# A change to a kernel

A Trainium2 kernel in raw Bass. Each change is traced through the code before it is run; then its result is given, and at the end why.

## The inputs

The reference program's inputs, by name, type and shape:

~~~text
dense_ctx: float32 [512, 16]
ids: int32 [512, 26]
tbl_0: float32 [12500, 32]
tbl_1: float32 [12500, 32]
tbl_2: float32 [1000, 32]
tbl_3: float32 [125000, 32]
tbl_4: float32 [12500, 32]
tbl_5: float32 [125000, 32]
tbl_6: float32 [1000, 32]
tbl_7: float32 [1000, 32]
tbl_8: float32 [12500, 32]
tbl_9: float32 [1000, 32]
tbl_10: float32 [1250, 32]
tbl_11: float32 [12500, 32]
tbl_12: float32 [125000, 32]
tbl_13: float32 [125000, 32]
tbl_14: float32 [1250, 32]
tbl_15: float32 [125000, 32]
tbl_16: float32 [1000, 32]
tbl_17: float32 [12500, 32]
tbl_18: float32 [1250, 32]
tbl_19: float32 [125000, 32]
tbl_20: float32 [12500, 32]
tbl_21: float32 [1250, 32]
tbl_22: float32 [125000, 32]
tbl_23: float32 [1250, 32]
tbl_24: float32 [1250, 32]
tbl_25: float32 [1250, 32]
W_top1: float32 [272, 512]
b_top1: float32 [512]
W_top2: float32 [512, 256]
b_top2: float32 [256]
W_top3: float32 [256, 1]
L0_rec_W1: float32 [128, 26, 26]
L0_rec_b1: float32 [128]
L0_rec_W2: float32 [128, 128, 26]
L0_rec_b2: float32 [128]
~~~

## The kernel

This version passes the check below.

~~~python
from contextlib import ExitStack
import concourse.bass as bass
from concourse import mybir
F32 = mybir.dt.float32
I32 = mybir.dt.int32
ALU = mybir.AluOpType
ACT = mybir.ActivationFunctionType
P = 128
EMB = 32
FIELDS = 26
HALF = FIELDS // 2
SHIFTS = HALF // 2 + 1
WRAP = SHIFTS - 1
HPAIR = HALF * SHIFTS
PAIRS = 2 * HPAIR + 1
C1 = PAIRS - P
ONE = FIELDS
JW = FIELDS + 1
H = 128
BATCH = 512
TILES = BATCH // P
QUADS = 4
GROUPS = P // QUADS
GSTEP = 4
STEPS = GROUPS // GSTEP
NSTEP = GSTEP * QUADS
COL_A = P + 96
COL_B = COL_A + HALF + WRAP
PCOLS = COL_B + HALF + WRAP
M1 = 96 + HALF
PARTS = [(0, 13, COL_A), (13, 20, COL_B), (20, 26, COL_B + 7)]
D_CTX = 16
N_TOP1 = 512
N_TOP2 = 256
MT1 = N_TOP1 // P
MT2 = N_TOP2 // P
def dlrm_tower(nc, dense_ctx, ids, tables, W_top1, b_top1, W_top2, b_top2, W_top3, W1, b1, W2, b2, out):
    with ExitStack() as ctx:
        def sb(name, shape, dt=F32):
            return ctx.enter_context(nc.sbuf_tensor(name, shape, dt))
        def sem(name):
            return ctx.enter_context(nc.semaphore(name))
        w1 = sb("w1", [P, FIELDS, FIELDS])
        w2 = sb("w2", [P, H, FIELDS])
        wt1 = sb("wt1", [P, 2, N_TOP1])
        wt1c = sb("wt1c", [D_CTX, N_TOP1])
        wt2 = sb("wt2", [P, MT1, N_TOP2])
        vec = sb("vec", [10, P])
        dctx = sb("dctx", [P, TILES, D_CTX])
        ident = sb("ident", [P, P])
        ones = sb("ones", [P, P])
        vecT = sb("vecT", [P, 10])
        b2x32 = sb("b2x32", [P, 1])
        dctxT = sb("dctxT", [D_CTX, BATCH])
        w2t = sb("w2t", [P, FIELDS, H])
        w1ab = sb("w1ab", [P, HALF, HALF])
        w1s = sb("w1s", [P, PAIRS])
        ct = [sb(f"ct{s}", [P, HALF, HALF, HALF]) for s in range(2)]
        cross = sb("cross", [P, FIELDS, PAIRS])
        v0 = sb("v0", [P, FIELDS, H])
        v1 = sb("v1", [P, HALF, H])
        w1sT0 = sb("w1sT0", [P, H])
        w1sT1 = sb("w1sT1", [64, H])
        wabT = sb("wabT", [P, HALF, H])
        idx = [sb(f"idx{i}", [P, FIELDS], I32) for i in range(2)]
        rows = sb("rows", [P, FIELDS, EMB])
        prod = sb("prod", [P, GROUPS, PCOLS])
        diag = sb("diag", [P, GROUPS, JW, QUADS])
        t0 = sb("t0", [P, JW, P])
        t1 = sb("t1", [P, HALF + 1, P])
        gram = sb("gram", [P, HALF, P])
        z = [sb(f"z{i}", [P, P]) for i in range(2)]
        zc = sb("zc", [D_CTX, P])
        h1 = sb("h1", [P, MT1, P])
        h2 = sb("h2", [P, MT2, P])
        y = sb("y", [1, BATCH])
        bank = [ctx.enter_context(nc.psum_tensor(f"bank{i}", [P, 512], F32)) for i in range(8)]
        MOM = [(bank[0], bank[1]), (bank[2], bank[3])]
        Z1, Z2, L1, L2 = bank[4], bank[5], bank[6], bank[7]
        SETUP_BANKS = 6
        s_w1, s_w2, s_vec, s_ctx, s_wt = (sem(n) for n in ("s_w1", "s_w2", "s_vec", "s_ctx", "s_wt"))
        s_idx = [sem(f"s_idx{i}") for i in range(2)]
        s_got = [sem(f"s_got{i}") for i in range(3)]
        s_ident = sem("s_ident")
        s_pad = sem("s_pad")
        s_dv = sem("s_dv")
        s_w1s = sem("s_w1s")
        s_cross = sem("s_cross")
        s_su = sem("s_su")
        s_sf = sem("s_sf")
        s_turn = [sem(f"s_turn{i}") for i in range(3)]
        s_dup = sem("s_dup")
        s_diag = sem("s_diag")
        s_pa = sem("s_pa")
        s_pb = sem("s_pb")
        s_mom = sem("s_mom")
        s_e1 = sem("s_e1")
        s_e0 = sem("s_e0")
        s_eg = sem("s_eg")
        s_z = sem("s_z")
        s_zs = sem("s_zs")
        s_zc = sem("s_zc")
        s_l1 = sem("s_l1")
        s_h1 = sem("s_h1")
        s_l2 = sem("s_l2")
        s_h2 = sem("s_h2")
        s_l3 = sem("s_l3")
        s_y = sem("s_y")
        s_out = sem("s_out")
        s_go = sem("s_go")
        setup = [("vec", 0, 1), ("ctx", 0, TILES)]
        setup += [("w2t", j, min(4, FIELDS - j)) for j in range(0, FIELDS, 4)]
        setup += [("ctA", x, min(3, HALF - x)) for x in range(0, HALF, 3)]
        setup += [("ctB", x, min(3, HALF - x)) for x in range(0, HALF, 3)]
        setup += [("wabT", x, min(4, HALF - x)) for x in range(0, HALF, 4)]
        setup += [("w1sT", 0, 2)]
        setup += [("v0", j, min(4, FIELDS - j)) for j in range(0, FIELDS, 4)]
        setup += [("v1", j, min(4, FIELDS - j)) for j in range(0, FIELDS, 4)]
        where = {}
        for q, (kind, first, n) in enumerate(setup):
            where[kind, first] = q + 1
        done = {kind: where[kind, first] for kind, first, n in setup}
        block = ctx.enter_context(nc.Block())
        @block.sync
        def _(sp):
            ids_v = ids.rearrange("(t p) f -> t p f", p=P)
            for i in range(2):
                sp.dma_start(idx[i][:], ids_v[i]).then_inc(s_idx[i], 16)
            sp.dma_start(w2[:], W2).then_inc(s_w2, 16)
            sp.dma_start(w1[:], W1).then_inc(s_w1, 16)
            sp.dma_start(wt1[:], W_top1[0:2 * H, :].rearrange("(c p) n -> p c n", p=P)).then_inc(s_wt, 16)
            sp.dma_start(wt1c[:], W_top1[2 * H:2 * H + D_CTX, :]).then_inc(s_wt, 16)
            sp.dma_start(wt2[:], W_top2.rearrange("(c p) n -> p c n", p=P)).then_inc(s_wt, 16)
            for i in range(2):
                for part, (f0, f1, _) in enumerate(PARTS):
                    sp.wait_ge(s_got[part], 16 * (f1 - f0) * (i + 1))
                sp.dma_start(idx[i][:], ids_v[2 + i]).then_inc(s_idx[i], 16)
            sp.wait_ge(s_y, TILES)
            sp.dma_start(out.rearrange("(o b) c -> o (b c)", o=1), y[:]).then_inc(s_out, 16)
            sp.wait_ge(s_out, 16)
        @block.gpsimd
        def _(pool):
            nc.gpsimd.memset(ones[:], 1.0).then_inc(s_ident, 1)
            pool.wait_ge(s_ident, 1)
            nc.gpsimd.affine_select(out=ident[:], in_=ones[:], compare_op=ALU.is_equal, fill=0.0, base=0,
                                    pattern=[[-1, P]], channel_multiplier=1).then_inc(s_ident, 1)
            with nc.gpsimd.Fori(0, TILES // 2) as u:
                for i in range(2):
                    pool.wait_ge(s_idx[i], u * 16 + 16)
                    for part, (f0, f1, _) in enumerate(PARTS):
                        pool.wait_ge(s_turn[part], u * 2 + i + 1)
                        pool.sem_inc(s_go, 1)
                        for f in range(f0, f1):
                            pool.indirect_dma_start(
                                rows[:, f, :], None, tables[f],
                                bass.IndirectOffsetOnAxis(ap=idx[i][:, f:f + 1], axis=0)).then_inc(s_got[part], 16)
        @block.tensor
        def _(pe):
            pe.sem_inc(s_mom, STEPS)
            pe.sem_inc(s_z, 1)
            pe.sem_inc(s_l1, 1)
            pe.wait_ge(s_ident, 2)
            for q, (kind, x0, n) in enumerate(setup):
                ps = bank[q % SETUP_BANKS]
                if q >= SETUP_BANKS:
                    pe.wait_ge(s_sf, q - SETUP_BANKS + 1)
                if kind == "vec":
                    pe.wait_ge(s_vec, 80)
                    mm = nc.tensor.transpose(ps[:, 0:10], vec[:], ident[0:10, 0:10])
                elif kind == "ctx":
                    pe.wait_ge(s_ctx, 16)
                    for i in range(n):
                        mm = nc.tensor.transpose(ps[0:D_CTX, i * P:(i + 1) * P], dctx[:, i, :], ident[:])
                elif kind == "w2t":
                    if x0 == 0:
                        pe.wait_ge(s_w2, 16)
                    for i in range(n):
                        mm = nc.tensor.transpose(ps[:, i * H:(i + 1) * H], w2[:, :, x0 + i], ident[:])
                elif kind in ("ctA", "ctB"):
                    if x0 == 0:
                        pe.wait_ge(s_w1s, 1)
                        pe.wait_ge(s_sf, done["w2t"])
                    lo = 0 if kind == "ctA" else HALF
                    rhs = w1ab[:] if kind == "ctA" else w1ab[:].rearrange("h b a -> h a b")
                    for i in range(n):
                        mm = nc.tensor.matmul(ps[:, i * HALF * HALF:(i + 1) * HALF * HALF], w2t[:, lo + x0 + i, :], rhs,
                                              start=True, stop=True)
                elif kind == "wabT":
                    for i in range(n):
                        mm = nc.tensor.transpose(ps[0:HALF, i * H:(i + 1) * H], w1ab[:, x0 + i, :], ident[:])
                elif kind == "w1sT":
                    pe.wait_ge(s_w1s, 2)
                    nc.tensor.transpose(ps[:, 0:H], w1s[:, 0:P], ident[:])
                    mm = nc.tensor.transpose(ps[0:C1, H:2 * H], w1s[:, P:PAIRS], ident[:])
                elif kind == "v0":
                    if x0 == 0:
                        pe.wait_ge(s_cross, 1)
                    for i in range(n):
                        cols = slice(i * H, (i + 1) * H)
                        nc.tensor.matmul(ps[:, cols], w1s[:, 0:P], w2t[:, x0 + i, :], start=True, stop=False)
                        mm = nc.tensor.matmul(ps[:, cols], cross[:, x0 + i, 0:P], ident[:], start=False, stop=True)
                elif kind == "v1":
                    for i in range(n):
                        cols = slice(i * H, (i + 1) * H)
                        adds = x0 + i < HALF
                        mm = nc.tensor.matmul(ps[0:C1, cols], w1s[:, P:PAIRS], w2t[:, x0 + i, :], start=True, stop=not adds)
                        if adds:
                            mm = nc.tensor.matmul(ps[0:C1, cols], cross[:, x0 + i, P:PAIRS], ident[:],
                                                  start=False, stop=True)
                mm.then_inc(s_su, 1)
            pe.wait_ge(s_sf, len(setup))
            pe.wait_ge(s_pad, 1)
            pe.wait_ge(s_wt, 48)
            with nc.tensor.Fori(0, TILES) as t:
                pe.wait_ge(s_diag, t * 12 + 12)
                pe.wait_ge(s_pa, t + 1)
                for s in range(STEPS):
                    m0, m1 = MOM[s % 2]
                    pe.wait_ge(s_pb, t * STEPS + s + 1)
                    if s >= 2:
                        pe.wait_ge(s_e0, t * STEPS + s - 1)
                        pe.wait_ge(s_eg, t * STEPS + s - 1)
                    for g in range(GSTEP):
                        G = s * GSTEP + g
                        mov = diag[:, G, :, :].rearrange("p j r -> p (j r)")
                        nc.tensor.matmul(m0[:, g * P:g * P + JW * QUADS], prod[:, G, 0:P], mov, start=True, stop=True)
                        mm = nc.tensor.matmul(m1[0:M1, g * P:g * P + JW * QUADS], prod[:, G, P:P + M1], mov,
                                              start=True, stop=True)
                    mm.then_inc(s_mom, 1)
                pe.wait_ge(s_e0, t * STEPS + STEPS)
                for j in range(FIELDS):
                    nc.tensor.matmul(Z2[:, 0:P], v0[:, j, :], t0[:, j, :], start=j == 0, stop=False)
                nc.tensor.matmul(Z1[:, 0:P], w1sT0[:], t0[:, ONE, :], start=True, stop=False)
                for s in range(HALF):
                    nc.tensor.matmul(Z2[:, 0:P], v1[0:64 + C1, s, :], t1[0:64 + C1, s, :], start=False,
                                     stop=s == HALF - 1)
                nc.tensor.matmul(Z1[:, 0:P], w1sT1[0:C1, :], t1[0:C1, HALF, :], start=False, stop=False)
                pe.wait_ge(s_eg, t * STEPS + STEPS)
                for b in range(HALF):
                    mm = nc.tensor.matmul(Z1[:, 0:P], wabT[96:96 + HALF, b, :], gram[96:96 + HALF, b, :],
                                          start=False, stop=b == HALF - 1)
                mm.then_inc(s_z, 1)
                pe.wait_ge(s_zs, t * 2 + 2)
                pe.wait_ge(s_zc, t + 1)
                for m in range(MT1):
                    cols = slice(m * P, (m + 1) * P)
                    nc.tensor.matmul(L1[:, cols], wt1c[:, cols], zc[:], start=True, stop=False)
                    nc.tensor.matmul(L1[:, cols], wt1[:, 0, cols], z[0][:], start=False, stop=False)
                    mm = nc.tensor.matmul(L1[:, cols], wt1[:, 1, cols], z[1][:], start=False, stop=True)
                mm.then_inc(s_l1, 1)
                pe.wait_ge(s_h1, t * MT1 + MT1)
                for m in range(MT2):
                    cols = slice(m * P, (m + 1) * P)
                    for c in range(MT1):
                        mm = nc.tensor.matmul(L2[:, cols], wt2[:, c, cols], h1[:, c, :], start=c == 0, stop=c == MT1 - 1)
                mm.then_inc(s_l2, 1)
                pe.wait_ge(s_h2, t * MT2 + MT2)
                for c in range(MT2):
                    mm = nc.tensor.matmul(L1[0:1, 0:P], vecT[:, 8 + c:9 + c], h2[:, c, :], start=c == 0, stop=c == MT2 - 1)
                mm.then_inc(s_l3, 1)
        @block.scalar
        def _(act):
            act.dma_start(vec[0:1, :], b1.rearrange("(o n) -> o n", o=1)).then_inc(s_vec, 16)
            act.dma_start(vec[1:2, :], b2.rearrange("(o n) -> o n", o=1)).then_inc(s_vec, 16)
            act.dma_start(vec[2:6, :], b_top1.rearrange("(o n) -> o n", n=P)).then_inc(s_vec, 16)
            act.dma_start(vec[6:8, :], b_top2.rearrange("(o n) -> o n", n=P)).then_inc(s_vec, 16)
            act.dma_start(vec[8:10, :], W_top3.rearrange("(o n) c -> o (n c)", n=P)).then_inc(s_vec, 16)
            act.dma_start(dctx[:], dense_ctx.rearrange("(t p) c -> p t c", p=P)).then_inc(s_ctx, 16)
            for q, (kind, x0, n) in enumerate(setup):
                ps = bank[q % SETUP_BANKS]
                act.wait_ge(s_su, q + 1)
                if kind == "vec":
                    ins = nc.scalar.copy(vecT[:], ps[:, 0:10])
                elif kind == "ctx":
                    ins = nc.scalar.copy(dctxT[:], ps[0:D_CTX, 0:BATCH])
                elif kind == "w2t":
                    ins = nc.scalar.copy(w2t[:, x0:x0 + n, :], ps[:, 0:n * H].rearrange("p (j h) -> p j h", h=H))
                elif kind in ("ctA", "ctB"):
                    ins = nc.scalar.copy(ct[kind == "ctB"][:, x0:x0 + n, :, :].rearrange("p x b a -> p (x b a)"),
                                         ps[:, 0:n * HALF * HALF])
                elif kind == "wabT":
                    ins = nc.scalar.copy(wabT[96:96 + HALF, x0:x0 + n, :],
                                         ps[0:HALF, 0:n * H].rearrange("p (j h) -> p j h", h=H))
                elif kind == "w1sT":
                    nc.scalar.copy(w1sT0[:], ps[:, 0:H])
                    ins = nc.scalar.copy(w1sT1[0:C1, :], ps[0:C1, H:2 * H])
                elif kind == "v0":
                    ins = nc.scalar.copy(v0[:, x0:x0 + n, :], ps[:, 0:n * H].rearrange("p (j h) -> p j h", h=H))
                elif kind == "v1":
                    if x0 == 0:
                        act.wait_ge(s_pad, 1)
                    both = ps[0:C1, 0:n * H].rearrange("p (s o h) -> p s o h", o=2, h=H)
                    half = slice(x0 // 2, x0 // 2 + n // 2)
                    nc.scalar.copy(v1[0:C1, half, :], both[:, :, 0, :])
                    ins = nc.scalar.copy(v1[64:64 + C1, half, :], both[:, :, 1, :])
                ins.then_inc(s_sf, 1)
            with nc.scalar.Fori(0, TILES) as t:
                act.wait_ge(s_mom, t * STEPS + STEPS)
                act.wait_ge(s_pad, 1)
                for part, (f0, f1, col) in enumerate(PARTS):
                    act.wait_ge(s_turn[part], t + 2)
                    for r in range(QUADS):
                        q = slice(32 * r, 32 * r + 32)
                        nc.scalar.copy(diag[q, :, f0:f1, r], prod[q, :, col:col + f1 - f0]).then_inc(s_diag, 1)
                for s in range(STEPS):
                    m0, m1 = MOM[s % 2]
                    n = slice(s * NSTEP, (s + 1) * NSTEP)
                    act.wait_ge(s_mom, t * STEPS + STEPS + s + 1)
                    if s == 0:
                        act.wait_ge(s_z, t + 1)
                    def view(m, p, j0, j1, step):
                        return m[0:p, :].rearrange("p (g j r) -> p j g r", g=GSTEP, r=QUADS)[:, j0:j1:step]
                    def dst(x, p0, p, js):
                        return x[p0:p0 + p, js, n].rearrange("p j (g r) -> p j g r", r=QUADS)
                    nc.scalar.copy(dst(t1, 0, C1, slice(0, HALF + 1)), view(m1, C1, 0, JW, 2))
                    nc.scalar.copy(dst(t1, 64, C1, slice(0, HALF)), view(m1, C1, 1, JW, 2)).then_inc(s_e1, 1)
                    nc.scalar.copy(dst(t0, 0, P, slice(0, JW)), view(m0, P, 0, JW, 1)).then_inc(s_e0, 1)
                act.wait_ge(s_l1, t + 2)
                for m in range(MT1):
                    nc.scalar.activation(h1[:, m, :], L1[:, m * P:(m + 1) * P], ACT.Relu,
                                         bias=vecT[:, 2 + m:3 + m]).then_inc(s_h1, 1)
                act.wait_ge(s_l2, t + 1)
                for m in range(MT2):
                    nc.scalar.activation(h2[:, m, :], L2[:, m * P:(m + 1) * P], ACT.Relu,
                                         bias=vecT[:, 6 + m:7 + m]).then_inc(s_h2, 1)
        @block.vector
        def _(dve):
            chain = [0]
            def link(ins):
                chain[0] += 1
                ins.then_inc(s_dv, 1)
            def linked():
                dve.wait_ge(s_dv, chain[0])
            for part in range(3):
                dve.sem_inc(s_turn[part], 1)
            link(nc.vector.memset(prod[:, :, PAIRS:COL_A], 0.0))
            link(nc.vector.memset(prod[:, :, PAIRS - 1], 1.0))
            link(nc.vector.memset(diag[:], 0.0))
            link(nc.vector.memset(t1[32:64, :, :], 0.0))
            link(nc.vector.memset(v1[32:64, :, :], 0.0))
            linked()
            for r in range(QUADS):
                ins = nc.vector.memset(diag[32 * r:32 * r + 32, :, ONE, r], 1.0)
            ins.then_inc(s_pad, 1)
            dve.wait_ge(s_w1, 16)
            nc.vector.tensor_tensor(w1ab[:], w1[:, 0:HALF, HALF:FIELDS].rearrange("h a b -> h b a"),
                                    w1[:, HALF:FIELDS, 0:HALF], ALU.add).then_inc(s_w1s, 1)
            w1f = w1[:].rearrange("h i l -> h (i l)")
            step = FIELDS + 1
            def diagonal(i, l, n):
                a = i * FIELDS + l
                return w1f[:, a:a + (n - 1) * step + 1:step]
            for side in range(2):
                o = side * HALF
                for d in range(SHIFTS):
                    c = side * HPAIR + d * HALF
                    if d == 0:
                        nc.vector.tensor_copy(w1s[:, c:c + HALF], diagonal(o, o, HALF))
                        continue
                    k = HALF - d
                    nc.vector.tensor_tensor(w1s[:, c:c + k], diagonal(o, o + d, k), diagonal(o + d, o, k), ALU.add)
                    nc.vector.tensor_tensor(w1s[:, c + k:c + HALF], diagonal(o + k, o, d), diagonal(o, o + k, d), ALU.add)
            dve.wait_ge(s_sf, where["vec", 0])
            nc.vector.tensor_scalar(b2x32[:], vecT[:, 1:2], float(EMB), None, ALU.mult)
            nc.vector.tensor_copy(w1s[:, PAIRS - 1:PAIRS], vecT[:, 0:1]).then_inc(s_w1s, 1)
            link(nc.vector.memset(cross[:, 0:HALF, 0:HPAIR], 0.0))
            link(nc.vector.memset(cross[:, HALF:FIELDS, HPAIR:P], 0.0))
            link(nc.vector.memset(cross[:, 0:HALF, PAIRS - 1], 0.0))
            for side in range(2):
                dve.wait_ge(s_sf, done["ctB" if side else "ctA"])
                js = slice(HALF, FIELDS) if side == 0 else slice(0, HALF)
                for d in range(SHIFTS):
                    for i0, n, up in ((0, HALF - d, d), (HALF - d, d, d - HALF)):
                        if n == 0:
                            continue
                        c = side * HPAIR + d * HALF + i0
                        dest = cross[:, js, c:c + n]
                        one = skew(ct[side], i0 + up, i0, n)
                        if d == 0:
                            nc.vector.tensor_copy(dest, one)
                        else:
                            ins = nc.vector.tensor_tensor(dest, one, skew(ct[side], i0, i0 + up, n), ALU.add)
            ins.then_inc(s_cross, 1)
            with nc.vector.Fori(0, TILES) as t:
                dve.wait_ge(s_mom, t * STEPS + STEPS)
                for part, (f0, f1, col) in enumerate(PARTS):
                    dve.wait_ge(s_got[part], (t + 1) * (16 * (f1 - f0)))
                    nc.vector.transpose(prod[:, :, col:col + f1 - f0].rearrange("p g f -> p f g"),
                                        rows[:, f0:f1, :]).then_inc(s_turn[part], 1)
                    if part == 0:
                        dve.wait_ge(s_turn[0], t + 2)
                        nc.vector.tensor_copy(prod[:, :, COL_A + HALF:COL_A + HALF + WRAP],
                                              prod[:, :, COL_A:COL_A + WRAP]).then_inc(s_dup, 1)
                        dve.wait_ge(s_dup, t * 2 + 1)
                        products(nc.vector, prod, 0, GROUPS, COL_A, 0).then_inc(s_pa, 1)
                    if part == 1:
                        dve.wait_ge(s_turn[1], t + 2)
                        nc.vector.tensor_copy(prod[:, :, COL_B + HALF:COL_B + HALF + WRAP],
                                              prod[:, :, COL_B:COL_B + WRAP]).then_inc(s_dup, 1)
                dve.wait_ge(s_turn[2], t + 2)
                dve.wait_ge(s_dup, t * 2 + 2)
                for s in range(STEPS + 2):
                    if s < STEPS:
                        products(nc.vector, prod, s * GSTEP, GSTEP, COL_B, HPAIR).then_inc(s_pb, 1)
                    if s >= 2:
                        m1 = MOM[s % 2][1]
                        dve.wait_ge(s_mom, t * STEPS + STEPS + s - 1)
                        dve.wait_ge(s_e1, t * STEPS + s - 1)
                        if s == 2:
                            dve.wait_ge(s_z, t + 1)
                        n = slice((s - 2) * NSTEP, (s - 1) * NSTEP)
                        nc.vector.tensor_copy(
                            gram[96:96 + HALF, :, n].rearrange("p j (g r) -> p j g r", r=QUADS),
                            m1[96:96 + HALF, :].rearrange("p (g j r) -> p j g r", g=GSTEP, r=QUADS)[:, HALF:FIELDS]
                        ).then_inc(s_eg, 1)
                dve.wait_ge(s_l1, t + 1)
                nc.vector.tensor_copy(zc[:].rearrange("p (g r) -> p r g", r=QUADS),
                                      dctxT[:, bass.ds(t * P, P)].rearrange("p (r g) -> p r g", r=QUADS)).then_inc(s_zc, 1)
                dve.wait_ge(s_z, t + 2)
                nc.vector.tensor_copy(z[0][:], Z1[:, 0:P]).then_inc(s_zs, 1)
                nc.vector.tensor_scalar(z[1][:], Z2[:, 0:P], b2x32[:, 0:1], None, ALU.add).then_inc(s_zs, 1)
                dve.wait_ge(s_l3, t + 1)
                nc.vector.tensor_copy(y[0:1, bass.ds(t * P, P)].rearrange("p (r g) -> p r g", r=QUADS),
                                      L1[0:1, 0:P].rearrange("p (g r) -> p r g", r=QUADS)).then_inc(s_y, 1)
def skew(ct, x, a, n):
    return with_dims(ct[:, x, :, a:a + 1], [HALF, HALF], [HALF * HALF + 1, n])
def with_dims(ap, *dims):
    return bass.AP(tensor=ap.tensor, offset=ap.offset, ap=[list(ap.ap[0])] + [list(d) for d in dims])
def products(eng, prod, g0, groups, col, pair0):
    dst = prod[:, g0:g0 + groups, pair0:pair0 + HPAIR].rearrange("p g (d i) -> p g d i", i=HALF)
    start = prod[:, g0:g0 + groups, col:col + HALF]
    left = with_dims(start, [PCOLS, groups], [0, SHIFTS], [1, HALF])
    right = with_dims(start, [PCOLS, groups], [1, SHIFTS], [1, HALF])
    return eng.tensor_tensor(dst, left, right, ALU.mult)
NAMES = (["dense_ctx", "ids"] + [f"tbl_{i}" for i in range(FIELDS)]
         + ["W_top1", "b_top1", "W_top2", "b_top2", "W_top3", "L0_rec_W1", "L0_rec_b1", "L0_rec_W2", "L0_rec_b2"])
def kernel(**inputs):
    import numpy as _np
    import concourse.bacc as _bacc
    from concourse import mybir as _mybir
    from concourse.bass_utils import run_bass_kernel_spmd as _run
    nc = _bacc.Bacc("TRN2", target_bir_lowering=False, num_devices=1)
    arrays, aps = {}, {}
    for name in NAMES:
        a = _np.ascontiguousarray(inputs[name])
        arrays[f"in_{name}_dram"] = a
        aps[name] = nc.dram_tensor(f"in_{name}_dram", a.shape, _mybir.dt.from_np(a.dtype), kind="ExternalInput").ap()
    out = nc.dram_tensor("out_0_dram", (BATCH, 1), _mybir.dt.float32, kind="ExternalOutput").ap()
    dlrm_tower(nc, aps["dense_ctx"], aps["ids"], [aps[f"tbl_{i}"] for i in range(FIELDS)],
               aps["W_top1"], aps["b_top1"], aps["W_top2"], aps["b_top2"], aps["W_top3"],
               aps["L0_rec_W1"], aps["L0_rec_b1"], aps["L0_rec_W2"], aps["L0_rec_b2"], out)
    r = _run(nc, [arrays], core_ids=[0])
    return r.results[0]["out_0_dram"]
~~~

## The check

Each version is built for the chip and then run in the instruction-level simulator with its race detector on. The run must end, and the outputs must be finite and agree with the reference within bounds. A version can fail by a data race, a semaphore race, a deadlock, NaN or inf, wrong values, a read of memory that it has not written, or a refusal by the build. The simulator fills memory that was never written with NaN and refuses most reads of bytes that still belong to an earlier tile.

## Change 1, to the kernel above

~~~diff
--- before.py
+++ after.py
@@ -24,7 +24,9 @@
 GSTEP = 4
 STEPS = GROUPS // GSTEP
 NSTEP = GSTEP * QUADS
+COL_A2 = P + 64
 COL_A = P + 96
+GB = HALF - HALF // 2
 COL_B = COL_A + HALF + WRAP
 PCOLS = COL_B + HALF + WRAP
 M1 = 96 + HALF
@@ -61,16 +63,15 @@
         v1 = sb("v1", [P, HALF, H])
         w1sT0 = sb("w1sT0", [P, H])
         w1sT1 = sb("w1sT1", [64, H])
-        wabT = sb("wabT", [P, HALF, H])
+        wabT = sb("wabT", [P, GB, H])
         idx = [sb(f"idx{i}", [P, FIELDS], I32) for i in range(2)]
         rows = sb("rows", [P, FIELDS, EMB])
         prod = sb("prod", [P, GROUPS, PCOLS])
         diag = sb("diag", [P, GROUPS, JW, QUADS])
         t0 = sb("t0", [P, JW, P])
         t1 = sb("t1", [P, HALF + 1, P])
-        gram = sb("gram", [P, HALF, P])
+        gram = sb("gram", [P, GB, P])
         z = [sb(f"z{i}", [P, P]) for i in range(2)]
-        zc = sb("zc", [D_CTX, P])
         h1 = sb("h1", [P, MT1, P])
         h2 = sb("h2", [P, MT2, P])
         y = sb("y", [1, BATCH])
@@ -99,7 +100,6 @@
         s_eg = sem("s_eg")
         s_z = sem("s_z")
         s_zs = sem("s_zs")
-        s_zc = sem("s_zc")
         s_l1 = sem("s_l1")
         s_h1 = sem("s_h1")
         s_l2 = sem("s_l2")
@@ -108,10 +108,10 @@
         s_y = sem("s_y")
         s_out = sem("s_out")
         s_go = sem("s_go")
-        setup = [("vec", 0, 1), ("ctx", 0, TILES)]
-        setup += [("w2t", j, min(4, FIELDS - j)) for j in range(0, FIELDS, 4)]
+        setup = [("w2t", j, min(4, FIELDS - j)) for j in range(0, FIELDS, 4)]
         setup += [("ctA", x, min(3, HALF - x)) for x in range(0, HALF, 3)]
         setup += [("ctB", x, min(3, HALF - x)) for x in range(0, HALF, 3)]
+        setup += [("vec", 0, 1), ("ctx", 0, TILES)]
         setup += [("wabT", x, min(4, HALF - x)) for x in range(0, HALF, 4)]
         setup += [("w1sT", 0, 2)]
         setup += [("v0", j, min(4, FIELDS - j)) for j in range(0, FIELDS, 4)]
@@ -126,7 +126,7 @@
             ids_v = ids.rearrange("(t p) f -> t p f", p=P)
             for i in range(2):
                 sp.dma_start(idx[i][:], ids_v[i]).then_inc(s_idx[i], 16)
-            sp.dma_start(w2[:], W2).then_inc(s_w2, 16)
+            sp.dma_start(w2[:, 0:H // 2, :], W2[:, 0:H // 2, :]).then_inc(s_w2, 16)
             sp.dma_start(w1[:], W1).then_inc(s_w1, 16)
             sp.dma_start(wt1[:], W_top1[0:2 * H, :].rearrange("(c p) n -> p c n", p=P)).then_inc(s_wt, 16)
             sp.dma_start(wt1c[:], W_top1[2 * H:2 * H + D_CTX, :]).then_inc(s_wt, 16)
@@ -158,7 +158,6 @@
         def _(pe):
             pe.sem_inc(s_mom, STEPS)
             pe.sem_inc(s_z, 1)
-            pe.sem_inc(s_l1, 1)
             pe.wait_ge(s_ident, 2)
             for q, (kind, x0, n) in enumerate(setup):
                 ps = bank[q % SETUP_BANKS]
@@ -173,7 +172,7 @@
                         mm = nc.tensor.transpose(ps[0:D_CTX, i * P:(i + 1) * P], dctx[:, i, :], ident[:])
                 elif kind == "w2t":
                     if x0 == 0:
-                        pe.wait_ge(s_w2, 16)
+                        pe.wait_ge(s_w2, 32)
                     for i in range(n):
                         mm = nc.tensor.transpose(ps[:, i * H:(i + 1) * H], w2[:, :, x0 + i], ident[:])
                 elif kind in ("ctA", "ctB"):
@@ -211,7 +210,7 @@
             pe.wait_ge(s_sf, len(setup))
             pe.wait_ge(s_pad, 1)
             pe.wait_ge(s_wt, 48)
-            with nc.tensor.Fori(0, TILES) as t:
+            def moments(t):
                 pe.wait_ge(s_diag, t * 12 + 12)
                 pe.wait_ge(s_pa, t + 1)
                 for s in range(STEPS):
@@ -227,39 +226,57 @@
                         mm = nc.tensor.matmul(m1[0:M1, g * P:g * P + JW * QUADS], prod[:, G, P:P + M1], mov,
                                               start=True, stop=True)
                     mm.then_inc(s_mom, 1)
+            def z2_first(t):
                 pe.wait_ge(s_e0, t * STEPS + STEPS)
                 for j in range(FIELDS):
                     nc.tensor.matmul(Z2[:, 0:P], v0[:, j, :], t0[:, j, :], start=j == 0, stop=False)
-                nc.tensor.matmul(Z1[:, 0:P], w1sT0[:], t0[:, ONE, :], start=True, stop=False)
+            def z2_rest_z1(t):
                 for s in range(HALF):
                     nc.tensor.matmul(Z2[:, 0:P], v1[0:64 + C1, s, :], t1[0:64 + C1, s, :], start=False,
                                      stop=s == HALF - 1)
+                nc.tensor.matmul(Z1[:, 0:P], w1sT0[:], t0[:, ONE, :], start=True, stop=False)
                 nc.tensor.matmul(Z1[:, 0:P], w1sT1[0:C1, :], t1[0:C1, HALF, :], start=False, stop=False)
                 pe.wait_ge(s_eg, t * STEPS + STEPS)
-                for b in range(HALF):
-                    mm = nc.tensor.matmul(Z1[:, 0:P], wabT[96:96 + HALF, b, :], gram[96:96 + HALF, b, :],
-                                          start=False, stop=b == HALF - 1)
+                for b in range(GB):
+                    mm = nc.tensor.matmul(Z1[:, 0:P], wabT[64:96 + HALF, b, :], gram[64:96 + HALF, b, :],
+                                          start=False, stop=b == GB - 1)
                 mm.then_inc(s_z, 1)
+            def mlp1(t):
                 pe.wait_ge(s_zs, t * 2 + 2)
-                pe.wait_ge(s_zc, t + 1)
                 for m in range(MT1):
                     cols = slice(m * P, (m + 1) * P)
-                    nc.tensor.matmul(L1[:, cols], wt1c[:, cols], zc[:], start=True, stop=False)
+                    nc.tensor.matmul(L1[:, cols], wt1c[:, cols], dctxT[:, bass.ds(t * P, P)], start=True, stop=False)
                     nc.tensor.matmul(L1[:, cols], wt1[:, 0, cols], z[0][:], start=False, stop=False)
                     mm = nc.tensor.matmul(L1[:, cols], wt1[:, 1, cols], z[1][:], start=False, stop=True)
                 mm.then_inc(s_l1, 1)
+            def mlp2(t):
                 pe.wait_ge(s_h1, t * MT1 + MT1)
                 for m in range(MT2):
                     cols = slice(m * P, (m + 1) * P)
                     for c in range(MT1):
                         mm = nc.tensor.matmul(L2[:, cols], wt2[:, c, cols], h1[:, c, :], start=c == 0, stop=c == MT1 - 1)
                 mm.then_inc(s_l2, 1)
+            def mlp3(t):
                 pe.wait_ge(s_h2, t * MT2 + MT2)
                 for c in range(MT2):
                     mm = nc.tensor.matmul(L1[0:1, 0:P], vecT[:, 8 + c:9 + c], h2[:, c, :], start=c == 0, stop=c == MT2 - 1)
                 mm.then_inc(s_l3, 1)
+            moments(0)
+            z2_first(0)
+            z2_rest_z1(0)
+            with nc.tensor.Fori(1, TILES) as t:
+                moments(t)
+                mlp1(t - 1)
+                z2_first(t)
+                mlp2(t - 1)
+                z2_rest_z1(t)
+                mlp3(t - 1)
+            mlp1(TILES - 1)
+            mlp2(TILES - 1)
+            mlp3(TILES - 1)
         @block.scalar
         def _(act):
+            act.dma_start(w2[:, H // 2:H, :], W2[:, H // 2:H, :]).then_inc(s_w2, 16)
             act.dma_start(vec[0:1, :], b1.rearrange("(o n) -> o n", o=1)).then_inc(s_vec, 16)
             act.dma_start(vec[1:2, :], b2.rearrange("(o n) -> o n", o=1)).then_inc(s_vec, 16)
             act.dma_start(vec[2:6, :], b_top1.rearrange("(o n) -> o n", n=P)).then_inc(s_vec, 16)
@@ -272,15 +289,22 @@
                 if kind == "vec":
                     ins = nc.scalar.copy(vecT[:], ps[:, 0:10])
                 elif kind == "ctx":
-                    ins = nc.scalar.copy(dctxT[:], ps[0:D_CTX, 0:BATCH])
+                    ins = nc.scalar.copy(dctxT[:].rearrange("c (t g r) -> c t r g", t=TILES, r=QUADS),
+                                         ps[0:D_CTX, 0:BATCH].rearrange("c (t r g) -> c t r g", t=TILES, r=QUADS))
                 elif kind == "w2t":
                     ins = nc.scalar.copy(w2t[:, x0:x0 + n, :], ps[:, 0:n * H].rearrange("p (j h) -> p j h", h=H))
                 elif kind in ("ctA", "ctB"):
                     ins = nc.scalar.copy(ct[kind == "ctB"][:, x0:x0 + n, :, :].rearrange("p x b a -> p (x b a)"),
                                          ps[:, 0:n * HALF * HALF])
                 elif kind == "wabT":
-                    ins = nc.scalar.copy(wabT[96:96 + HALF, x0:x0 + n, :],
-                                         ps[0:HALF, 0:n * H].rearrange("p (j h) -> p j h", h=H))
+                    if x0 == 0:
+                        act.wait_ge(s_pad, 1)
+                    src = ps[0:HALF, 0:n * H].rearrange("p (j h) -> p j h", h=H)
+                    lo = max(0, min(n, GB - x0))
+                    if lo:
+                        ins = nc.scalar.copy(wabT[64:64 + HALF, x0:x0 + lo, :], src[:, 0:lo, :])
+                    if lo < n:
+                        ins = nc.scalar.copy(wabT[96:96 + HALF, x0 + lo - GB:x0 + n - GB, :], src[:, lo:n, :])
                 elif kind == "w1sT":
                     nc.scalar.copy(w1sT0[:], ps[:, 0:H])
                     ins = nc.scalar.copy(w1sT1[0:C1, :], ps[0:C1, H:2 * H])
@@ -294,14 +318,14 @@
                     nc.scalar.copy(v1[0:C1, half, :], both[:, :, 0, :])
                     ins = nc.scalar.copy(v1[64:64 + C1, half, :], both[:, :, 1, :])
                 ins.then_inc(s_sf, 1)
-            with nc.scalar.Fori(0, TILES) as t:
+            def fill_diag(t):
                 act.wait_ge(s_mom, t * STEPS + STEPS)
-                act.wait_ge(s_pad, 1)
                 for part, (f0, f1, col) in enumerate(PARTS):
                     act.wait_ge(s_turn[part], t + 2)
                     for r in range(QUADS):
                         q = slice(32 * r, 32 * r + 32)
                         nc.scalar.copy(diag[q, :, f0:f1, r], prod[q, :, col:col + f1 - f0]).then_inc(s_diag, 1)
+            def copy_moments(t):
                 for s in range(STEPS):
                     m0, m1 = MOM[s % 2]
                     n = slice(s * NSTEP, (s + 1) * NSTEP)
@@ -315,7 +339,12 @@
                     nc.scalar.copy(dst(t1, 0, C1, slice(0, HALF + 1)), view(m1, C1, 0, JW, 2))
                     nc.scalar.copy(dst(t1, 64, C1, slice(0, HALF)), view(m1, C1, 1, JW, 2)).then_inc(s_e1, 1)
                     nc.scalar.copy(dst(t0, 0, P, slice(0, JW)), view(m0, P, 0, JW, 1)).then_inc(s_e0, 1)
-                act.wait_ge(s_l1, t + 2)
+            def copy_z(t):
+                act.wait_ge(s_z, t + 2)
+                nc.scalar.copy(z[0][:], Z1[:, 0:P]).then_inc(s_zs, 1)
+                nc.scalar.activation(z[1][:], Z2[:, 0:P], ACT.Identity, bias=b2x32[:, 0:1]).then_inc(s_zs, 1)
+            def mlp(t):
+                act.wait_ge(s_l1, t + 1)
                 for m in range(MT1):
                     nc.scalar.activation(h1[:, m, :], L1[:, m * P:(m + 1) * P], ACT.Relu,
                                          bias=vecT[:, 2 + m:3 + m]).then_inc(s_h1, 1)
@@ -323,6 +352,18 @@
                 for m in range(MT2):
                     nc.scalar.activation(h2[:, m, :], L2[:, m * P:(m + 1) * P], ACT.Relu,
                                          bias=vecT[:, 6 + m:7 + m]).then_inc(s_h2, 1)
+                act.wait_ge(s_l3, t + 1)
+                nc.scalar.copy(y[0:1, bass.ds(t * P, P)].rearrange("p (r g) -> p r g", r=QUADS),
+                               L1[0:1, 0:P].rearrange("p (g r) -> p r g", r=QUADS)).then_inc(s_y, 1)
+            fill_diag(0)
+            copy_moments(0)
+            with nc.scalar.Fori(1, TILES) as t:
+                fill_diag(t)
+                copy_z(t - 1)
+                copy_moments(t)
+                mlp(t - 1)
+            copy_z(TILES - 1)
+            mlp(TILES - 1)
         @block.vector
         def _(dve):
             chain = [0]
@@ -334,6 +375,8 @@
             for part in range(3):
                 dve.sem_inc(s_turn[part], 1)
             link(nc.vector.memset(prod[:, :, PAIRS:COL_A], 0.0))
+            link(nc.vector.memset(wabT[64:P, :, :], 0.0))
+            link(nc.vector.memset(gram[96:P, GB - 1, :], 0.0))
             link(nc.vector.memset(prod[:, :, PAIRS - 1], 1.0))
             link(nc.vector.memset(diag[:], 0.0))
             link(nc.vector.memset(t1[32:64, :, :], 0.0))
@@ -391,6 +434,7 @@
                         dve.wait_ge(s_turn[0], t + 2)
                         nc.vector.tensor_copy(prod[:, :, COL_A + HALF:COL_A + HALF + WRAP],
                                               prod[:, :, COL_A:COL_A + WRAP]).then_inc(s_dup, 1)
+                        nc.vector.tensor_copy(prod[:, :, COL_A2:COL_A2 + HALF], prod[:, :, COL_A:COL_A + HALF])
                         dve.wait_ge(s_dup, t * 2 + 1)
                         products(nc.vector, prod, 0, GROUPS, COL_A, 0).then_inc(s_pa, 1)
                     if part == 1:
@@ -409,19 +453,12 @@
                         if s == 2:
                             dve.wait_ge(s_z, t + 1)
                         n = slice((s - 2) * NSTEP, (s - 1) * NSTEP)
-                        nc.vector.tensor_copy(
-                            gram[96:96 + HALF, :, n].rearrange("p j (g r) -> p j g r", r=QUADS),
-                            m1[96:96 + HALF, :].rearrange("p (g j r) -> p j g r", g=GSTEP, r=QUADS)[:, HALF:FIELDS]
-                        ).then_inc(s_eg, 1)
-                dve.wait_ge(s_l1, t + 1)
-                nc.vector.tensor_copy(zc[:].rearrange("p (g r) -> p r g", r=QUADS),
-                                      dctxT[:, bass.ds(t * P, P)].rearrange("p (r g) -> p r g", r=QUADS)).then_inc(s_zc, 1)
-                dve.wait_ge(s_z, t + 2)
-                nc.vector.tensor_copy(z[0][:], Z1[:, 0:P]).then_inc(s_zs, 1)
-                nc.vector.tensor_scalar(z[1][:], Z2[:, 0:P], b2x32[:, 0:1], None, ALU.add).then_inc(s_zs, 1)
-                dve.wait_ge(s_l3, t + 1)
-                nc.vector.tensor_copy(y[0:1, bass.ds(t * P, P)].rearrange("p (r g) -> p r g", r=QUADS),
-                                      L1[0:1, 0:P].rearrange("p (g r) -> p r g", r=QUADS)).then_inc(s_y, 1)
+                        for p0, p, b0, b1_ in ((64, 32, 0, GB), (96, HALF, GB, HALF)):
+                            ins = nc.vector.tensor_copy(
+                                gram[p0:p0 + p, 0:b1_ - b0, n].rearrange("p j (g r) -> p j g r", r=QUADS),
+                                m1[p0:p0 + p, :].rearrange("p (g j r) -> p j g r", g=GSTEP,
+                                                           r=QUADS)[:, HALF + b0:HALF + b1_])
+                        ins.then_inc(s_eg, 1)
 def skew(ct, x, a, n):
     return with_dims(ct[:, x, :, a:a + 1], [HALF, HALF], [HALF * HALF + 1, n])
 def with_dims(ap, *dims):
~~~

### Trace

1. Hunks in order.
 - Constants: COL_A2 = 192 and GB = 13 - 6 = 7.
 - Buffers: `wabT` and `gram` shrink from 13 to 7 slots; `zc` and `s_zc` go.
 - Setup: "vec" and "ctx" move behind "ctB".
 - w2 load: split between SP and ACT; the wait becomes 32.
 - PE: the initial `s_l1` increment goes; the loop becomes functions, pipelined one tile; Z1 uses partitions 64:109; `dctxT` is the moving operand.
 - ACT: permuted `dctxT`, `wabT` in two row bands, `copy_z`, y; the `s_pad` wait moves.
 - DVE: two memsets, an A2 copy, a two-part gram copy; the zc, z and y blocks go.

2. w2 load. The halves 0:64 and 64:128 are disjoint, and each DMA adds 16 to `s_w2`. Could 32 be met before both land? The total ever added is 32, so `pe.wait_ge(s_w2, 32)` needs both full completions. The Trainium skill's DMA page says only the full count shows that all data landed; here the full sum is required.

3. Setup order. There are 7 w2t, 5 ctA, 5 ctB, then vec as number 18, ctx 19, 4 wabT, w1sT, 7 v0, 7 v1: 38 in all. Can DVE block PE in a cycle? DVE issues w1ab (`s_w1s` = 1) and then waits `s_sf` for 18. PE's ctA needs only `s_w1s` 1 and `s_sf` 7. ACT drains ctA, ctB and vec without DVE. At 18, DVE writes the last w1s column (`s_w1s` = 2), which w1sT needs, and then cross, which v0 needs. The wabT transposes need w1ab, already waited for at ctA. No cycle exists, and bank reuse still goes through `q - SETUP_BANKS + 1`.

4. `b2x32` has a new reader. DVE writes it and ACT now reads it as a bias. What orders them? The next DVE instruction carries `.then_inc(s_w1s, 1)`; PE waits for 2 at w1sT, its transpose raises `s_su`, and ACT waits on that well before the first `copy_z`. The DVE queue is strict FIFO by the skill, and the value is long finished by then.

5. wabT in two bands, with x0 = 0, 4, 8, 12.
 - x0=0, n=4: lo=4, rows 64:77, slots 0..3.
 - x0=4: lo=3, slots 4..6, then rows 96:109 slot 0 from `src[:, 3:4]`.
 - x0=8: lo=0, slots 1..4. x0=12, n=1: slot 5.

 Each pass defines `ins`. Slot 6 of rows 96:109 and rows 77:96 come from `memset(wabT[64:P, :, :], 0.0)`. That memset is a `link`, covered by `linked()` and then `s_pad`; ACT waits `s_pad` at x0 == 0 of wabT. The overwrite is ordered.

6. gram and prod. prod columns 183:224 are zeroed, and 192:205 then take the A fields each tile, so m1 rows 64..76 (prod column 128+64) hold A, rows 77..95 hold zero, and rows 96..108 hold A again. DVE copies m1[64:96], j 13..19, into slots 0..6, and m1[96:109], j 20..25, into slots 0..5. PE reads gram[64:109], slots 0..6. Is any byte unwritten? Only rows 96..108 slot 6 lack a copy, and `memset(gram[96:P, GB-1, :], 0.0)` fills them. The products pair field a with b = 0..6 and 7..12, the old 13 terms. Both operands start at partition 64 with 45 rows, within the upper half of the array.

7. A2 copy. It reads COL_A after `dve.wait_ge(s_turn[0], t + 2)`, and it precedes the products that raise `s_pa`. PE waits `s_pa` for t+1. The old A2 was last read by moments(t-1); DVE's tile starts with `s_mom` at 8t+8, the initial 8 plus 8 per tile. Both directions are ordered.

8. dctxT. The old zc mapped columns (r g) to (g r); the new ACT copy does that for each of 4 tiles at once, with four dims including partition, as other views have. PE reads it after `pe.wait_ge(s_sf, len(setup))`. The slice at t-1 runs 0, 128, 256 in the loop and 384 at the end.

9. Z1, Z2 and z. `copy_z(t)` waits `s_z` t+2: initial 1 plus t+1 tiles, so tile t's Z is complete. May z2_first(t) overwrite Z2 too early? In the loop, mlp1(t-1) comes first and waits `s_zs` 2t, after both copies. May copy_z(t) overwrite z while mlp1(t-1) reads? `s_z` t+2 comes from z2_rest_z1(t), issued behind mlp1(t-1), and matmuls complete in order by the skill. Z2 stays open across mlp2, but that writes L2, another bank, so no start flag clears its bits.

10. L1, L2, h1 and h2. Removing the initial `s_l1` matches ACT's `t + 1`.
 - mlp1(t-1) writes L1 after `s_zs` 2t; ACT raises that in iteration t, after the y copy of mlp(t-2) in iteration t-1. At the end, mlp1(3) needs `s_zs` 8, behind mlp(2).
 - mlp3 writes L1 after `s_h2`, behind all h1 reads.
 - h1 rewriting follows `s_l1`, behind PE's earlier mlp2. h2 follows `s_l2`, behind the earlier mlp3. L2 is rewritten only after `s_h1`, which ACT raises after the prior h2 reads.

11. Removed DVE waits (`s_l1`, `s_z` t+2, `s_l3`). DVE can run ahead; what still protects gram? `if s == 2: dve.wait_ge(s_z, t + 1)` means tile t-1 was consumed. ACT's t0 and t1 use the same count. MOM banks at s = 0, 1 are safe because z2_first(t-1) and z2_rest_z1(t-1) waited all `s_e0` and `s_eg` before moments(t). At m1, DVE waits `s_e1`, and `s_eg` sits on the second copy, so PE returns only after both.

12. Deadlock, by hand at t = 1. ACT fill_diag(1) needs `s_mom` 16 and DVE turns; copy_z(0) needs `s_z` 2, raised before the PE loop. PE moments(1) needs copies that ACT issues next. mlp1(0) has `s_zs` 2; z2_first(1) needs `s_e0` 16; mlp2(0) needs `s_h1` 4 after `s_l1` 1; z2_rest_z1(1) needs `s_eg` 16 from DVE, which does not wait on the MLP; mlp3(0) needs `s_h2` 2. The middle trip repeats this. At the end copy_z(3) has `s_z` 5, and `s_y` reaches 4.

13. Legality and space. `ACT.Identity` from PSUM with an fp32 [P,1] bias has the same form as Relu. Partition starts of the new operands are 0, 64 and 96. SBUF use falls. The dynamic `bass.ds` as a PE moving operand is new; the Trainium skill does not say whether the builder limits it, and no printed line refuses it.

14. Weighing. No count, buffer or order breaks. The riskiest new access is gram[96:109] slot 6, closed by `memset(gram[96:P, GB - 1, :], 0.0)`. The remaining doubt is the dynamic matmul operand. The forecast is that the version should pass.

Verdict before the run: it passes the check (chance of passing: 87 in 100).

### Result

The version failed with a data race.

~~~text
PsumBankConflict: PSUM bank conflict (core 0): PE WRITE(bank4) and the earlier PE WRITE(bank4) both use PSUM bank 4, partitions 0-31, and nothing orders them: the earlier instruction is PE instruction #268 and engine PE is only synchronized with PE instructions through #227. PSUM collision: two Tensor Engine matmuls from different row tiles (stationary operands at SBUF partitions 0 and 64, tiling mode 64x128) write the same PSUM bank quadrant (partitions 0-127 and 0-127) without ordering. The PE array runs different row tiles of one tiling mode concurrently; on trn2 this is NRT error 1004 (PSUM_COLLISION) at 4 or more fp32 columns per matmul and silently wrong sums at 1-2 columns.
Prior Instruction I-601 :  PE Matmult out=[dt.float32@bank4_set:[[512, 128], [1, 128]]] in=[dt.float32@t1_set+1664:[[1792, 55], [1, 128]], dt.float32@w1sT1_set:[[128, 55], [1, 128]]] start_tensor_calc=False stop_tensor_calc=False tile_size=(64, 128) tile_position=(0, 0) 
Current Instruction I-603 :  PE Matmult wait:S[s_eg]>=8 out=[dt.float32@bank4_set:[[512, 128], [1, 128]]] in=[dt.float32@gram_set+57344:[[896, 45], [1, 128]], dt.float32@wabT_set+57344:[[896, 45], [1, 128]]] start_tensor_calc=False stop_tensor_calc=False tile_size=(64, 128) tile_position=(64, 0) 
~~~

## Trying a fix

The message names two PE writes to bank 4, which is `Z1`. The earlier, I-601, multiplies `w1sT1[0:C1, :]` by `t1[0:C1, HALF, :]`: 55 rows from partition 0, tile size (64, 128), position (0, 0). The current, I-603, is the first `wabT[64:96 + HALF, b, :]` matmul: 45 rows from partition 64, the same tile size, position (64, 0). Its `s_eg` wait orders it behind DVE, not behind I-601. Before the change its 13 rows from 96 fitted a 32-row tile, another tiling mode. Step 5 of the PSUM question was queue order, which does not hold two row tiles apart. A repair must stop these operands from being two row tiles of one mode. Contracting rows 0:109 takes all four row groups and keeps seven matmuls; rows 0 to 63 must then hold zeros in both operands. Padding `w1sT1` and `t1` would touch more lines. No other printed pair of matmuls into one bank uses two row positions of one tiling mode.

~~~diff
--- before.py
+++ after.py
@@ -239,5 +239,5 @@
                 pe.wait_ge(s_eg, t * STEPS + STEPS)
                 for b in range(GB):
-                    mm = nc.tensor.matmul(Z1[:, 0:P], wabT[64:96 + HALF, b, :], gram[64:96 + HALF, b, :],
+                    mm = nc.tensor.matmul(Z1[:, 0:P], wabT[0:96 + HALF, b, :], gram[0:96 + HALF, b, :],
                                           start=False, stop=b == GB - 1)
                 mm.then_inc(s_z, 1)
@@ -376,6 +376,6 @@
                 dve.sem_inc(s_turn[part], 1)
             link(nc.vector.memset(prod[:, :, PAIRS:COL_A], 0.0))
-            link(nc.vector.memset(wabT[64:P, :, :], 0.0))
-            link(nc.vector.memset(gram[96:P, GB - 1, :], 0.0))
+            link(nc.vector.memset(wabT[:], 0.0))
+            link(nc.vector.memset(gram[:], 0.0))
             link(nc.vector.memset(prod[:, :, PAIRS - 1], 1.0))
             link(nc.vector.memset(diag[:], 0.0))
~~~

The gram matmuls now span rows 0 to 108, a full-height tile, so no second row position of the 64-row mode writes `Z1`. `L1` already mixes a short tile with full-height ones. The added rows multiply zero by zero, and both memsets precede `linked()` and `s_pad`, which ACT and PE wait for. Buffer sizes and counts stay. The remaining risk is a fault hidden later in the pipelined loop, since the run stopped in the first tile. Chance of passing: 88 in 100.

The patched version passed the check.

The run confirms that full-height contractions remove the conflict; it was not made on a chip. The patch cures the fault, keeps seven matmuls and gives up only their shorter row tile, with larger memsets. Padding `w1sT1` and its `t1` slot would serve as well. "Step 5 of the PSUM question" should name step 9. "must stop" is too strong: ordering the pair by a completion wait would do. "must then hold zeros in both operands" is too: zeros in one and finite values in the other suffice.

## Why change 1 failed

The rule comes from the message and the Trainium skill's PSUM page: different row tiles of one tiling mode must not write one bank and quadrant at the same time, and software must order them. Completion in queue order does not prevent the overlap. The page's measured result is error 1004 at four or more fp32 columns, so the fault is real on a chip too. Before the change the two heights likely gave two tiling modes.

The trace in hindsight. Step 6 stopped short at a true sentence: "Both operands start at partition 64 with 45 rows, within the upper half of the array." It had the start and the height, but checked only that the shape is legal. It did not ask which row tile that is, or which one the matmul just before it in `z2_rest_z1` uses.

Step 9 visited Z1 and Z2 but dealt only with waits and start flags, with "matmuls complete in order by the skill". That holds for the semaphore it was used for, yet says nothing on two row tiles overlapping in a bank. Step 13 listed partition starts 0, 64 and 96 without pairing them, and step 14's "No count, buffer or order breaks" falls with it. The recounts in steps 3, 5 and 12 hold.

To carry over. When a change alters a matmul's contraction rows, its output bank or its place in the order, round its row range and that of every other matmul into the same PSUM bank and quadrant to a row tile, and look for two different tiles of one mode with no completion wait or explicit drain that orders them. A wait on another engine's semaphore between them does not by itself order the pair.
